# A change to a kernel

A Trainium2 kernel in Tile for eight cores. Each change is traced through the code before it is run; then its result is given, and at the end why.

## The inputs

From the reference program:

~~~python
kernel_name = 'mk_prb_d1_jaxref_r8_c9dc63'
_drawn_inputs = setup_float32
def setup_float32(seed: int=0):
    np.random.seed(seed)
    _w = jnp.asarray
    def _L0_attn_setup():
        import jax, jax.numpy as jnp
        import numpy as np
        HEADS = 16
        SCALE = 8.0
        EPS = 1e-12
        def _l2norm(t):
            n = jnp.sqrt(jnp.sum(t * t, axis=-1, keepdims=True))
            return t / jnp.maximum(n, EPS)
        key = jax.random.key(0)
        k0, k1, k2, k3, k4 = jax.random.split(key, 5)
        b, n, d = (1, 512, 128)
        w_scale = 1.0 / np.sqrt(d)
        return {'x': jax.random.normal(k0, (b, n, d), dtype=jnp.float32), 'Wq': jax.random.normal(k1, (d, d), dtype=jnp.float32) * w_scale, 'Wk': jax.random.normal(k2, (d, d), dtype=jnp.float32) * w_scale, 'Wv': jax.random.normal(k3, (d, d), dtype=jnp.float32) * w_scale, 'Wo': jax.random.normal(k4, (d, d), dtype=jnp.float32) * w_scale}
    _L0_attn_in = _L0_attn_setup()
    def _L0_ffn_setup():
        import jax, jax.numpy as jnp
        import numpy as np
        B, S, H, M, E, K = (4, 256, 128, 512, 8, 2)
        key = jax.random.key(0)
        ks = jax.random.split(key, 6)
        x = jax.random.normal(ks[0], (B, S, H), dtype=jnp.float32)
        Wr = jax.random.normal(ks[1], (E, H), dtype=jnp.float32) * (1.0 / np.sqrt(H))
        W1 = jax.random.normal(ks[2], (E, M, H), dtype=jnp.float32) * np.sqrt(2.0 / (H + M))
        b1 = jax.random.normal(ks[3], (E, M), dtype=jnp.float32) * 1e-06
        W2 = jax.random.normal(ks[4], (E, H, M), dtype=jnp.float32) * np.sqrt(2.0 / (H + M))
        b2 = jax.random.normal(ks[5], (E, H), dtype=jnp.float32) * 1e-06
        return {'x': x, 'Wr': Wr, 'W1': W1, 'b1': b1, 'W2': W2, 'b2': b2}
    _L0_ffn_in = _L0_ffn_setup()
    _d = {'L0_attn_x': _L0_attn_in['x'], 'L0_attn_Wq': _L0_attn_in['Wq'], 'L0_attn_Wk': _L0_attn_in['Wk'], 'L0_attn_Wv': _L0_attn_in['Wv'], 'L0_attn_Wo': _L0_attn_in['Wo'], 'L0_ffn_Wr': _L0_ffn_in['Wr'], 'L0_ffn_W1': _L0_ffn_in['W1'], 'L0_ffn_b1': _L0_ffn_in['b1'], 'L0_ffn_W2': _L0_ffn_in['W2'], 'L0_ffn_b2': _L0_ffn_in['b2']}
    _x0 = _d['L0_attn_x']
    _d['L0_attn_x'] = jax.random.normal(jax.random.fold_in(jax.random.key(0), 1), (16, 512, 128), dtype=_x0.dtype)
    del _x0
    return _d
def setup_float32(seed=0):
    import zlib
    import numpy as np
    out = dict(_drawn_inputs(seed))
    spreads = {}
    factors = {}
    for name, (base, spread) in spreads.items():
        noise = np.random.default_rng([zlib.crc32(name.encode()), seed]).standard_normal(out[name].shape)
        drawn = base * np.exp(spread * noise) if base else spread * noise
        out[name] = jnp.asarray(drawn.astype(out[name].dtype))
    for name, factor in factors.items():
        out[name] = (out[name] * factor).astype(out[name].dtype)
    return out
def setup_inputs():
    return {k: jnp.asarray(v).astype(jnp.bfloat16) for k, v in setup_float32(0).items()}
~~~

## The kernel

This version passes the check below. Parts that the changes do not touch are left out, as marked.

~~~python
import math
from concourse import mybir
import concourse.bass as bass
from concourse.masks import make_identity
BF = mybir.dt.bfloat16
F32 = mybir.dt.float32
U32 = mybir.dt.uint32
I32 = mybir.dt.int32
AF = mybir.ActivationFunctionType
ALU = mybir.AluOpType
AX = mybir.AxisListType
ET = mybir.EngineType
CORES = [list(range(8))]
CAP = 64
def input_shard_spec():
    return {"L0_attn_x": (("core_a", "core_b", "hbm"), None, None)}
def kernel(tc, ins, outs):
    nc = tc.nc
    x = ins["L0_attn_x"]
    W1, b1, W2, b2 = (ins["L0_ffn_" + n] for n in ("W1", "b1", "W2", "b2"))
    out = outs[0][:, :, :]
    with (
# ... lines 23 to 26 left out
        tc.psum_pool(name="pav", bufs=1) as pav,
        tc.psum_pool(name="pm", bufs=2) as pm,
        tc.manual_schedule(engines={ET.PE, ET.Activation, ET.DVE, ET.Pool}),
    ):
        def T(shape, dt, name):
            return cp.tile(shape, dt, name=name)
# ... lines 33 to 46 left out
        nc.sync.dma_start_transpose(xTf[:, :, 0:512], x[0])
        nc.scalar.dma_start(out=x_sb[:, 0:4], in_=xr[:, 0:4])
        nc.sync.dma_start(out=wqkv[:, 2], in_=ins["L0_attn_Wv"][:, :])
        nc.sync.dma_start(out=x_sb[:, 4:8], in_=xr[:, 4:8])
        nc.sync.dma_start_transpose(xTf[:, :, 512:1024], x[1])
        w1f = w1T[:].rearrange("p e c m -> p (e c m)").unsqueeze(1)
        w2f = w2T[:].rearrange("p c e h -> p c (e h)")
        W1r, W2r = W1.rearrange("e m h -> (e m) h"), W2.rearrange("e h m -> (e h) m")
        for i in range(2):
            nc.sync.dma_start_transpose(w1f[:, :, i * 2048:(i + 1) * 2048], W1r[i * 2048:(i + 1) * 2048])
            nc.sync.dma_start_transpose(w2f[:, :, i * 512:(i + 1) * 512], W2r[i * 512:(i + 1) * 512])
        nc.sync.dma_start(out=b1s[:], in_=b1[:, :])
        nc.sync.dma_start(out=wo[:], in_=ins["L0_attn_Wo"][:, :])
        nc.sync.dma_start(out=x2[:], in_=x.rearrange("b (t p k) d -> p (b t) (k d)", p=128, k=2))
        nc.gpsimd.dma_start(out=wr[:], in_=ins["L0_ffn_Wr"][:, :])
        eps = T([128, 1], F32, "eps")
        nc.gpsimd.memset(eps[:], 1e-5)
        ident = T([128, 128], BF, "ident")
        make_identity(nc, ident[:])
        msk = T([128, 16], F32, "msk")
        nc.gpsimd.memset(msk[:], 1.0)
        nc.gpsimd.affine_select(msk[:], msk[:], pattern=[[-8, 16]], compare_op=ALU.is_ge, fill=0.0, base=0, channel_multiplier=1)
        nc.gpsimd.affine_select(msk[:], msk[:], pattern=[[8, 16]], compare_op=ALU.is_ge, fill=0.0, base=7, channel_multiplier=-1)
        mskp = T([128, 16, 2], BF, "mskp")
        nc.gpsimd.tensor_copy(mskp[:], msk[:].unsqueeze(2).to_broadcast([128, 16, 2]))
        va = T([128, 8, 16, 9], BF, "va")
        for b in range(2):
            nc.gpsimd.memset(va[:, b * 4:b * 4 + 4, :, 8:9], 1.0)
        tri = T([128, 128], BF, "tri")
        nc.gpsimd.memset(tri[:], 1.0)
        nc.gpsimd.affine_select(tri[:], tri[:], pattern=[[1, 128]], compare_op=ALU.is_gt, fill=0.0, base=0, channel_multiplier=-1)
        trii = T([128, 128], BF, "trii")
        nc.gpsimd.memset(trii[:], 1.0)
        nc.gpsimd.affine_select(trii[:], trii[:], pattern=[[1, 128]], compare_op=ALU.is_ge, fill=0.0, base=0, channel_multiplier=-1)
        iota8 = T([128, 8], F32, "iota8")
        nc.gpsimd.iota(iota8[:], pattern=[[1, 8]], base=0, channel_multiplier=0, allow_small_or_imprecise_dtypes=True)
        ones1 = T([128, 1], F32, "ones1")
        nc.gpsimd.memset(ones1[:], 1.0)
        iotac = T([128, CAP], BF, "iotac")
        nc.gpsimd.iota(iotac[:], pattern=[[1, CAP]], base=1, channel_multiplier=0, allow_small_or_imprecise_dtypes=True)
        iota256 = T([128, 256], BF, "iota256")
        nc.gpsimd.iota(iota256[:], pattern=[[1, 2], [2, 128]], base=0, channel_multiplier=0, allow_small_or_imprecise_dtypes=True)
        inf = T([128, 8, 8, 2], BF, "inf")
        for par in range(2):
            nc.gpsimd.iota(inf[:, par::2, :, 0], pattern=[[0, 4], [0, 8]], base=128 * par, channel_multiplier=1, allow_small_or_imprecise_dtypes=True)
        rlog = T([128, 8], F32, "rlog")
        wall = T([128, 400], BF, "wall")
        st = T([128, 8, 6], F32, "st")
        mv = T([128, 8, 2], F32, "mv")
        stdx = T([128, 1], F32, "stdx")
        rstd = T([128, 8], F32, "rstd")
        fl = T([128, 8], F32, "fl")
        ss = T([128, 8, 32], F32, "ss")
        rin = T([128, 8, 32], F32, "rin")
        raw = T([128, 4, 384], F32, "raw")
        qx = T([128, 2, 16, 512], BF, "qx")
        qT = T([128, 2, 512], BF, "qT")
        kT = T([128, 2, 512], BF, "kT")
        b1T = T([128, 4, 8], F32, "b1T")
        cent = T([128, 128], BF, "cent")
        comb = T([128, 8, 2, 256], BF, "comb")
        y = T([128, 8, 4, 128], BF, "y")
        gx = T([64, 2, 64], BF, "gx")
        gT = T([128, 4, 2, 128], BF, "gT")
        sinf = T([128, 8, 4, 2], F32, "sinf")
        tokp = T([128, 8, 4, 2], BF, "tokp")
        xn = T([128, 8, 128], BF, "xn")
        disp = T([128, 8, 8, 2, CAP], BF, "disp")
        xs = T([128, 8, 8, CAP], BF, "xs")
        o = T([128, 8, 16, 8], BF, "o")
        gateb = T([128, 8, 8], BF, "gateb")
        own = [T([128, 256], BF, f"own{i}") for i in range(4)]
        acc3 = T([128, 256], F32, "acc3")
        oT3 = [T([128, 2, 128], BF, f"oT3{a}") for a in range(2)]
        every = [T([128, 8, 256], BF, f"every{i}") for i in range(4)]
        for par in range(2):
            nc.gpsimd.memset(disp[:, par::2, :, 1 - par], 0.0)
        nc.gpsimd.memset(b2s[:], 0.0)
        for t in range(8):
            nc.sync.dma_start(out=b2s[8 * t:8 * t + 8], in_=b2[:, :])
        def bnst(*ts):
            for t in ts:
                nc.vector.bn_stats(st[:, t], x_sb[:, t])
        def stats(R):
            for t in range(R.start, R.stop):
                nc.vector.bn_aggr(mv[:, t], st[:, t])
            nc.vector.tensor_scalar(fl[:, R], mv[:, R, 1], 1e-5, 1e-24, op0=ALU.add, op1=ALU.mult)
        def rstd_of(R):
            nc.scalar.activation(rlog[:, R], mv[:, R, 1], AF.Ln, bias=eps[:])
            nc.scalar.activation(rstd[:, R], rlog[:, R], AF.Exp, scale=-0.5)
        def floor(R):
            n = R.stop - R.start
            nc.vector.tensor_tensor(ss[:, R], ss[:, R], fl[:, R].unsqueeze(2).to_broadcast([128, n, 32]), op=ALU.max)
        def masks(b, hs, half=None):
            if half == 0 and len(hs) == 1:
                nc.vector.tensor_scalar(qx[:, b, hs[0], 0:256], qT[:, b, 0:256], msk[:, hs[0]:hs[0] + 1], None, op0=ALU.mult)
                return
            if half is None:
                for h in hs:
                    nc.vector.tensor_scalar(qx[:, b, h], qT[:, b], msk[:, h:h + 1], None, op0=ALU.mult)
                return
            C, n, h0 = slice(half * 256, half * 256 + 256), len(hs), hs[0]
            nc.vector.tensor_tensor(
                qx[:, b, h0:h0 + n, C].rearrange("p h (i k) -> p h i k", k=2),
                qT[:, b, C].rearrange("p (i k) -> p i k", k=2).unsqueeze(1).to_broadcast([128, n, 128, 2]),
                mskp[:, h0:h0 + n].unsqueeze(2).to_broadcast([128, n, 128, 2]), op=ALU.mult)
        wrf = T([8, 128], F32, "wrf")
        wrm = T([8, 1], F32, "wrm")
        wrh = T([8, 2, 128], BF, "wrh")
        def router_w():
            nc.vector.tensor_reduce(wrm[:], wr[:], op=ALU.add, axis=AX.X)
            nc.vector.tensor_scalar(wrm[:], wrm[:], 1.0 / 128.0, None, op0=ALU.mult)
            nc.vector.tensor_scalar(wrf[:], wr[:], wrm[:], None, op0=ALU.subtract)
            nc.vector.tensor_copy(wrh[:, 0], wrf[:])
            nc.vector.tensor_tensor(wrh[:, 1], wrf[:], wrh[:, 0], op=ALU.subtract)
        def router_wT():
            pwr = pm.tile([128, 2, 8], BF, name="pwr", tag="m")
            for i in range(2):
                nc.tensor.transpose(pwr[:, i], wrh[:, i], ident[0:8, 0:8])
            nc.vector.tensor_copy(wall[:, 384:400], pwr[:].rearrange("p a e -> p (a e)"))
        def xn_some(*ts):
            for t in ts:
                nc.gpsimd.tensor_scalar(xn[:, t], x_sb[:, t], mv[:, t, 0:1], rstd[:, t:t + 1], op0=ALU.subtract, op1=ALU.mult)
        def warm(pool, tag, n):
            wt = pool.tile([128, 512], F32, name="wt", tag=tag)
            for _ in range(n):
                nc.tensor.matmul(wt[:], lhsT=xT[:, 0], rhs=xT[:, 0:4].rearrange("p t i -> p (t i)"), start=True, stop=True)
        nc.scalar.preload_act_table_set("natural_log_exp_and_others")
        nc.vector.tensor_scalar(cent[:], ident[:], -1.0 / 128.0, None, op0=ALU.add)
        wf = wqkv[:].rearrange("p a f -> p (a f)")
        pw = pm.tile([128, 256], F32, name="pw", tag="m")
        nc.tensor.matmul(pw[:], lhsT=cent[:], rhs=wf[:, 0:256], start=True, stop=True)
        nc.scalar.copy(wall[:, 0:256], pw[:])
        router_w()
        bnst(0, 1)
        stats(slice(0, 2))
        prs = [pu.tile([128, 2, 256], F32, name="pr", tag="u"), pav.tile([128, 2, 256], F32, name="pr1", tag="av0")]
        sqs = []
        for i in range(2):
            for j in range(2):
                nc.tensor.matmul(prs[i][:, j], lhsT=xT[:, i * 2 + j], rhs=wall[:, 0:256], start=True, stop=True)
            sqs.append(wp.tile([128, 2, 256], F32, name="sq"))
            nc.scalar.activation(sqs[i][:], prs[i][:], AF.Square)
        pwv = pm.tile([128, 128], F32, name="pwv", tag="m")
        nc.tensor.matmul(pwv[:], lhsT=cent[:], rhs=wf[:, 256:384], start=True, stop=True)
        warm(pu, "u", 5)
        nrm = T([128, 4, 32], F32, "nrm")
        def qk_norm(i):
            R = slice(2 * i, 2 * i + 2)
            nc.vector.tensor_reduce(ss[:, R], sqs[i][:].rearrange("p t (h d) -> p t h d", d=8), op=ALU.add, axis=AX.X)
        def qk_rsqrt(i):
            R = slice(2 * i, 2 * i + 2)
            nc.scalar.activation(nrm[:, R], ss[:, R], AF.Ln, scale=2.0 ** 40)
            nc.scalar.activation(rin[:, R], nrm[:, R], AF.Exp, bias=20 * math.log(2.0), scale=-0.5)
# ... lines 201 to 207 left out
        pv = pav.tile([128, 4, 128], F32, name="pv", tag="av1")
        for t in range(4):
            nc.tensor.matmul(pv[:, t], lhsT=xT[:, t], rhs=wall[:, 256:384], start=True, stop=True)
        qk = wp.tile([128, 4, 256], BF, name="qk")
        def qk_half(i):
            for t in (2 * i, 2 * i + 1):
                nc.vector.tensor_tensor(
                    qk[:, t].rearrange("p (h d) -> p h d", d=8),
                    prs[i][:, t % 2].rearrange("p (h d) -> p h d", d=8),
                    rin[:, t].unsqueeze(2).to_broadcast([128, 32, 8]), op=ALU.mult)
        def qk_xpose(i, k_eng):
            pk = pm.tile([128, 2, 128], BF, name="pk", tag="m")
            pqq = pm.tile([128, 2, 128], BF, name="pqq", tag="m")
            for j in range(2):
                nc.tensor.transpose(pqq[:, j], qk[:, 2 * i + j, 0:128], ident[:])
                nc.tensor.transpose(pk[:, j], qk[:, 2 * i + j, 128:256], ident[:])
            C = slice(i * 256, i * 256 + 256)
            nc.vector.tensor_copy(qT[:, 0, C], pqq[:].rearrange("p t i -> p (t i)"))
            k_eng(kT[:, 0, C], pk[:].rearrange("p t i -> p (t i)"))
        def va_copy(*ts):
            for t in ts:
                nc.scalar.activation(va[:, t, :, 0:8], pv[:, t].rearrange("p (h d) -> p h d", d=8), AF.Copy, scale=rstd[:, t:t + 1])
# ... lines 230 to 235 left out
        for h in range(4):
            masks(0, [h], 0)
        va_copy(2, 3)
        xn_some(0, 1, 2, 3)
        def qk_late():
            qk_half(1)
        def qk_late_x():
            qk_xpose(1, nc.vector.tensor_copy)
        def units():
            dg = lambda h0, a: [(h0 + k, it, it) for k in range(4) for it in (a, a + 1)]
            f1 = lambda h0: [(h0 + k, 1, 0) for k in range(8)]
            f2 = [(h, 2, jt) for h in range(16) for jt in (0, 1)]
            f3 = [(h, 3, jt) for h in range(16) for jt in (0, 1, 2)]
            d = lambda h0, it: [(h0 + k, it, it) for k in range(8)]
            c8 = lambda f: [f[i:i + 8] for i in range(0, len(f), 8)]
            y2, y3 = c8(f2), c8(f3)
            return [dg(0, 0), dg(4, 0), f1(0), dg(8, 0), dg(12, 0), f1(8),
                    y2[0], y2[1], d(0, 2), y2[2], d(8, 2), y2[3],
                    y3[0], d(0, 3), y3[1], y3[2], d(8, 3), y3[3], y3[4], y3[5]]
        def qk_exp(b, unit):
            u = pu.tile([128, 8, 128], F32, name="u", tag="u")
            for n, (h, it, jt) in enumerate(unit):
                nc.tensor.matmul(u[:, n], lhsT=kT[:, b, jt * 128:(jt + 1) * 128], rhs=qx[:, b, h, it * 128:(it + 1) * 128], start=True, stop=True)
            E = ep.tile([128, 8, 128], BF, name="E")
            nc.scalar.activation(E[:], u[:], AF.Exp, bias=-8.0, scale=8.0)
            if unit[0][1] == unit[0][2] and not (b == 1 and US.index(unit) in DVE_DIAG):
                nc.gpsimd.affine_select(E[:], E[:], pattern=[[0, 8], [1, 128]], compare_op=ALU.is_ge, fill=0.0, base=0, channel_multiplier=-1)
            return E
        def bank(b, g):
            if (b, g) not in live:
                live[b, g] = pav.tile([128, (288, 144, 208)[g]], F32, name=f"avt{g}", tag=f"av{g % 2}")
                return live[b, g], True
            return live[b, g], False
        def av(b, un, E):
            g = 0 if un < 6 else 1 if un < 12 else 2
            for n, (h, it, jt) in enumerate(US[un]):
                a, new = bank(b, g)
                c = (it * 16 if g == 0 else 0) * 9 + h * 9
                nc.tensor.matmul(a[:, c:c + 9], lhsT=E[:, n], rhs=va[:, b * 4 + jt, h], start=new, stop=(un in (5, 11, 19) and n == 7))
        US = units()
        live = {}
        DVE_DIAG = (3, 4, 8, 10)
        def attn_loop(b, bg, first=None, tail=()):
            Es = {0: first or qk_exp(b, US[0])}
            if first is None:
                masks(0, range(4, 8), 0)
            for n in range(20):
                if n + 1 < 20:
# ... lines 284 to 294 left out
        def attn_norm(b, g):
            its = ((0, 1), (2,), (3,))[g]
            n = len(its)
            a = live[b, g][:, 0:144 * n].rearrange("p (t h d) -> p t h d", t=n, h=16)
            rs = wp.tile([128, 2, 16], F32, name="rs")
            nc.vector.reciprocal(rs[:, 0:n], a[:, :, :, 8])
            for k, it in enumerate(its):
                nc.vector.tensor_tensor(o[:, b * 4 + it], a[:, k, :, 0:8], rs[:, k].unsqueeze(2).to_broadcast([128, 16, 8]), op=ALU.mult)
        sq1 = T([128, 4, 256], F32, "sq1")
        qk1 = T([128, 4, 256], BF, "qk1")
        def proj1(t):
            pr = pav.tile([128, 384], F32, name="prb", tag="av1")
            nc.tensor.matmul(pr[:], lhsT=xT[:, 4 + t], rhs=wall[:, 0:384], start=True, stop=True)
            nc.scalar.copy(raw[:, t], pr[:])
            nc.gpsimd.tensor_tensor(sq1[:, t], raw[:, t, 0:256], raw[:, t, 0:256], op=ALU.mult)
        def b1_reduce(i):
            R = slice(4 + 2 * i, 6 + 2 * i)
            nc.vector.tensor_reduce(ss[:, R], sq1[:, 2 * i:2 * i + 2].rearrange("p t (h d) -> p t h d", d=8), op=ALU.add, axis=AX.X)
            if i == 1:
                floor(slice(4, 8))
        def newton():
            s, r = ss[:, 4:8], rin[:, 4:8]
            h, t1 = (wp.tile([128, 4, 32], F32, name=n) for n in ("nh", "nt"))
            nc.vector.tensor_scalar(r.bitcast(U32), s.bitcast(U32), 1, None, op0=ALU.logical_shift_right)
            nc.vector.tensor_scalar(r.bitcast(U32), r.bitcast(U32), -1.0, float(0x5F3759DF), op0=ALU.mult, op1=ALU.add)
            for _ in range(2):
                nc.vector.tensor_tensor(t1[:], r, r, op=ALU.mult)
                nc.vector.scalar_tensor_tensor(h[:], s, -0.5, t1[:], op0=ALU.mult, op1=ALU.mult)
                nc.vector.scalar_tensor_tensor(r, h[:], 1.5, r, op0=ALU.add, op1=ALU.mult)
        def b1_scale():
            for t in range(4):
                nc.gpsimd.tensor_tensor(qk1[:, t].rearrange("p (h d) -> p h d", d=8), raw[:, t, 0:256].rearrange("p (h d) -> p h d", d=8),
                                        rin[:, 4 + t].unsqueeze(2).to_broadcast([128, 32, 8]), op=ALU.mult)
        def b1_v():
            for t in range(4):
                nc.gpsimd.tensor_scalar(va[:, 4 + t, :, 0:8], raw[:, t, 256:384].rearrange("p (h d) -> p h d", d=8), rstd[:, 4 + t:5 + t], None, op0=ALU.mult)
        qks = {}
        def b1_xpose(i, *ts):
            if i not in qks:
                qks[i] = pav.tile([128, 4, 128], BF, name=f"pqk{i}", tag=f"av{i}")
            for t in ts:
                nc.tensor.transpose(qks[i][:, t], qk1[:, t, i * 128:i * 128 + 128], ident[:])
            if 3 in ts:
                nc.vector.tensor_copy((qT, kT)[i][:, 1], qks[i][:].rearrange("p t i -> p (t i)"))
# ... lines 339 to 346 left out
        def router_logits():
            pl = pm.tile([128, 8, 8], F32, name="pl", tag="m")
            for t in range(8):
                for k in range(2):
                    nc.tensor.matmul(pl[:, t], lhsT=xT[:, t], rhs=wall[:, 384 + 8 * k:392 + 8 * k], start=(k == 0), stop=(k == 1))
            nc.vector.tensor_copy(lg[:], pl[:])
        def router_top():
            for t in range(8):
                nc.vector.max(mx[:, t], lg[:, t])
        def router_top2():
            for t in range(8):
                nc.vector.max_index(ix[:, t], mx[:, t], lg[:, t])
            nc.vector.tensor_copy(ixf[:], ix[:, :, 0:2])
            nc.vector.tensor_tensor(gw[:, 1], mx[:, :, 1], mx[:, :, 0], op=ALU.subtract)
            for k in range(2):
                nc.vector.tensor_tensor(ohs[k][:], iota8[:].unsqueeze(1).to_broadcast([128, 8, 8]), ixf[:, :, k:k + 1].to_broadcast([128, 8, 8]), op=ALU.is_equal)
            nc.vector.tensor_tensor(ohb[:], ohs[0][:], ohs[1][:], op=ALU.add)
        pps = []
        def router_pos():
            pps.append(pm.tile([128, 8, 8], F32, name="ppos", tag="m"))
            nc.tensor.matmul(pps[0][:].rearrange("p t e -> p (t e)"), lhsT=tri[:], rhs=ohb[:].rearrange("p t e -> p (t e)"), start=True, stop=True)
            for k in range(2):
                nc.vector.scalar_tensor_tensor(pos1[:, :, :, k], pps[0][:], 1.0, ohb[:], op0=ALU.add, op1=ALU.mult)
        def router_exp():
            nc.vector.tensor_tensor(gw[:, 1], gw[:, 1], rstd[:], op=ALU.mult)
            nc.scalar.activation(gw[:, 1], gw[:, 1], AF.Exp)
        def router_gate():
            nc.vector.tensor_scalar(gw[:, 0], gw[:, 1], 1.0, None, op0=ALU.add)
            nc.vector.reciprocal(gw[:, 0], gw[:, 0])
            nc.vector.tensor_tensor(gw[:, 1], gw[:, 1], gw[:, 0], op=ALU.mult)
            idx_pos()
            for k in range(2):
                nc.gpsimd.tensor_tensor(ohs[k][:], ohs[k][:], gw[:, k].unsqueeze(2).to_broadcast([128, 8, 8]), op=ALU.mult)
            nc.gpsimd.tensor_tensor(gateb[:], ohs[0][:], ohs[1][:], op=ALU.add)
            nc.gpsimd.tensor_copy(inf[:, :, :, 1], gateb[:])
        pds = {}
        def disp_build(t):
            nc.vector.tensor_tensor(disp[:, t, :, t % 2].rearrange("p e (c k) -> p e c k", k=2), iotac[:].rearrange("p (c k) -> p c k", k=2).unsqueeze(1).to_broadcast([128, 8, CAP // 2, 2]),
                                    pos1[:, t].unsqueeze(2).to_broadcast([128, 8, CAP // 2, 2]), op=ALU.is_equal)
        def disp_mm(t):
            pds[t] = pm.tile([128, 8, CAP], F32, name="pd", tag="m")
            nc.tensor.matmul(pds[t][:], lhsT=xn[:, t], rhs=disp[:, t, :, t % 2], start=True, stop=True)
        def disp_evac(t, copy=nc.vector.tensor_copy):
            copy(xs[:, :, t], pds.pop(t)[:])
        def info(*ts):
            a, new = bank(0, 2)
            pi = a[:, 144:208].rearrange("p (e t k) -> p e t k", e=8, t=4)
            for t in ts:
                for e in range(8):
                    nc.tensor.matmul(pi[:, e, t // 2], lhsT=disp[:, t, e].rearrange("p k c -> p (k c)"), rhs=inf[:, t, e], start=(new and t == ts[0] and e == 0), stop=False)
        def info_evac():
            pi = live[0, 2][:, 144:208].rearrange("p (e t k) -> p e t k", e=8, t=4)
            nc.vector.tensor_copy(sinf[:], pi)
            nc.vector.tensor_copy(tokp[:], pi[:, :, :, 0:1].to_broadcast([128, 8, 4, 2]))
        def b1_bias():
            pb = pm.tile([128, 4, 8], BF, name="pb", tag="m")
            for c in range(4):
                nc.tensor.transpose(pb[:, c], b1s[:, c * 128:(c + 1) * 128], ident[0:8, 0:8])
            nc.vector.tensor_copy(b1T[:], pb[:])
        def gate_T():
            pg = pm.tile([64, 128], BF, name="pg", tag="m")
            nc.tensor.transpose(pg[:], gateb[:].rearrange("p t e -> p (t e)"), ident[:])
            nc.vector.tensor_copy(gx[:].rearrange("r k q -> r q k"), pg[:].rearrange("r (q k) -> r q k", k=2))
            for k in range(2):
                for a in range(2):
                    nc.gpsimd.tensor_tensor(gT[0:64, :, k, a * 64:a * 64 + 64], gx[:, k].unsqueeze(1).to_broadcast([64, 4, 64]),
                                            msk[0:64, a:8:2].unsqueeze(2).to_broadcast([64, 4, 64]), op=ALU.mult)
        def comb_build(tp, h):
            E = slice(4 * h, 4 * h + 4)
            nc.vector.tensor_tensor(
                comb[:, E, tp // 2].rearrange("p e (c k) -> p e c k", k=2),
                iota256[:].rearrange("p (c k) -> p c k", k=2).unsqueeze(1).to_broadcast([128, 4, 128, 2]),
                tokp[:, E, tp].unsqueeze(2).to_broadcast([128, 4, 128, 2]), op=ALU.is_equal)
        hbs, pys = {}, {}
        def up(e, cc):
            if cc == 0:
                hbs[e] = wp.tile([128, 4, 512], BF, name="hb", bufs=3)
            u = pu.tile([128, 2, 512], F32, name="u2", tag="u")
            for ci in range(2):
                nc.tensor.matmul(u[:, ci], lhsT=w1T[:, e, cc * 2 + ci], rhs=xs[:, e].rearrange("p t c -> p (t c)"), start=True, stop=True)
            for ci in range(2):
                c = cc * 2 + ci
                nc.scalar.activation(hbs[e][:, c], u[:, ci], AF.Gelu, bias=b1T[:, c, e:e + 1])
        def down(e, half):
            if half == 0:
                pys[e] = pm.tile([128, 4, 128], F32, name="py", tag="m")
            for tp in (2 * half, 2 * half + 1):
                for c in range(4):
                    nc.tensor.matmul(pys[e][:, tp], lhsT=hbs[e][:, c, tp * 128:(tp + 1) * 128], rhs=w2T[:, c, e], start=(c == 0), stop=(c == 3))
            if half == 1:
                nc.vector.tensor_tensor(y[:, e], pys[e][:], sinf[:, e, :, 1:2].to_broadcast([128, 4, 128]), op=ALU.mult)
                y_store(e)
        oTs, pfs = {}, {}
        def o_xpose(g, pool, tag):
            po = pool.tile([128, 2, 128], BF, name="po", tag=tag)
            for i in range(2):
                nc.tensor.transpose(po[:, i], o[:, 2 * g + i].rearrange("p h d -> p (h d)"), ident[:])
            oTs[g] = wp.tile([128, 2, 128], BF, name="oT")
            for k in range(2):
                nc.vector.tensor_copy(oTs[g][:, k].rearrange("f (a q) -> f a q", a=2), po[:].rearrange("f a (q k) -> f a q k", k=2)[:, :, :, k])
        def combine(g, lo, hi):
            if lo == 0:
                pfs[g] = pm.tile([128, 2, 128], F32, name="pf", tag="m")
            es = range(8) if g in (0, 3) else ()
            mms = [(k, e) for k in range(2) for e in (None, *es)]
            for n, (k, e) in list(enumerate(mms))[lo:hi]:
                l, r = (gT[:, g, k], b2s[:]) if e is None else (comb[:, e, g // 2, k * 128:(k + 1) * 128], y[:, e, g])
                nc.tensor.matmul(pfs[g][:, k], lhsT=l, rhs=r, start=(n == 0), stop=False)
        def o_xpose_half(a):
            po = pav.tile([128, 128], BF, name="po3", tag="av1")
            nc.tensor.transpose(po[:], o[:, 6 + a].rearrange("p h d -> p (h d)"), ident[:])
            nc.vector.tensor_copy(oT3[a][:, :, a * 64:a * 64 + 64], po[:].rearrange("f (q k) -> f k q", k=2))
        def finish_half(a):
            H = slice(a * 64, a * 64 + 64)
            if a == 1:
                pfs[3] = pm.tile([128, 2, 128], F32, name="pf", tag="m")
            for k in range(2):
                nc.tensor.matmul(pfs[3][:, k], lhsT=oT3[a][:, k], rhs=wo[:], start=(a == 1), stop=(a == 1 or k == 1))
            base = x2[:, 3] if a == 0 else acc3[:]
            nc.vector.tensor_tensor(own[3][H], pfs[3][H].rearrange("p k d -> p (k d)"), base[H], op=ALU.add)
            if a == 0:
                L = slice(64, 128)
# ... lines 469 to 473 left out
        def finish(g):
            for k in range(2):
                nc.tensor.matmul(pfs[g][:, k], lhsT=oTs[g][:, k], rhs=wo[:], start=False, stop=(k == 1))
            if g in (1, 2):
                ysum_of(g)
            nc.vector.tensor_tensor(own[g][:], pfs[g][:].rearrange("p k d -> p (k d)"), ysum[g - 1][:] if g in (1, 2) else x2[:, g], op=ALU.add)
            cc.remote_dma_broadcast_einops(every[g][:], own[g][:], remote_sem=cc.sems[g], repeat="R p f -> S p R f")
            cc.wait_inc(cc.sems[g], 16, acquire=[every[g][:]])
            nc.sync.dma_start(out=out.rearrange("(r b) (t p k) d -> b t p r (k d)", b=2, p=128, k=2)[g // 2][g % 2], in_=every[g][:])
        P = lambda f, *a: (lambda: f(*a))
# ... lines 484 to 491 left out
        def idx_pos():
            for k in range(2):
                nc.gpsimd.tensor_tensor(pk8[:, k], ohs[k][:, 2:6], pos1[:, 2:6, :, 0], op=ALU.mult)
        def idx_perm():
            nc.gpsimd.memset(perm[:], 0.0)
            for a in range(2):
                for k in range(2):
                    nc.gpsimd.tensor_copy(perm[:, a, k, 64 * a:64 * a + 64], ident[:].rearrange("p (q k) -> p q k", k=2)[:, :, k])
        def idx_parts():
            G = nc.gpsimd
# ... lines 502 to 507 left out
            for g in range(2):
                G.tensor_scalar(phi[:, :, 2 * g:2 * g + 2], ixf[:, 2 + 2 * g:4 + 2 * g].rearrange("p t k -> p k t"), 2.0, g - 16.0, op0=ALU.mult, op1=ALU.add)
            G.tensor_tensor(phi[:], phi[:], pok[:], op=ALU.mult)
            v = lambda x: x[:].rearrange("p k (g a) -> p a g k", a=2)
            for a in range(2):
                G.tensor_scalar(il[:, a, :, :, 0], v(phi)[:, a], 16.0, None, op0=ALU.add)
                G.tensor_tensor(il[:, a, :, :, 1], v(psl)[:, a], v(pok)[:, a], op=ALU.mult)
        def idx_mm():
            px = pm.tile([128, 2, 2, 2, 2], F32, name="px", tag="m")
            for k in range(2):
                for a in range(2):
                    nc.tensor.matmul(px[:, k].rearrange("p g w h -> p (g w h)"), lhsT=perm[:, a, k], rhs=il[:, a].rearrange("p g w h -> p (g w h)"), start=(a == 0), stop=(a == 1))
            pxs = wp.tile([128, 2, 2, 2, 2], F32, name="pxs")
            nc.vector.tensor_copy(pxs[:], px[:])
            nc.vector.scalar_tensor_tensor(idx[:], pxs[:, :, :, :, 0], 128.0, pxs[:, :, :, :, 1], op0=ALU.mult, op1=ALU.add)
        def y_store(e):
            nc.sync.dma_start(out=yd[e * 256:e * 256 + 256, :].rearrange("(g s) d -> s g d", g=2), in_=y[:, e, 1:3])
        def fetch(g, k):
            for w in range(2):
                nc.gpsimd.indirect_dma_start(out=yg[:, g - 1, w, k], out_offset=None, in_=yd[:, :], in_offset=bass.IndirectOffsetOnAxis(ap=idx[:, k, g - 1, w:w + 1], axis=0))
        def ysum_of(g):
            s = ysum[g - 1]
            nc.vector.tensor_tensor(s[:], yg[:, g - 1, 0].rearrange("p k d -> p (k d)"), yg[:, g - 1, 1].rearrange("p k d -> p (k d)"), op=ALU.add)
            nc.vector.tensor_tensor(s[:], s[:], x2[:, g], op=ALU.add)
        chk = T([128, 8, 32], F32, "chk")
        cnt = T([128, 2], F32, "cnt")
        flag = T([1, 3], I32, "flag")
        def guard_sq():
            for _ in range(2):
                nc.gpsimd.tensor_tensor(chk[:], (ss, chk)[_][:], rin[:], op=ALU.mult)
        def guard():
            nc.vector.tensor_reduce(cnt[:, 1:2], pos1[:, :, :, 0], op=ALU.max, axis=AX.XY)
            nc.vector.tensor_scalar(chk[:], chk[:], 1.05, None, op0=ALU.is_le)
            nc.vector.tensor_scalar(cnt[:, 1:2], cnt[:, 1:2], CAP + 0.5, 256.0, op0=ALU.is_le, op1=ALU.mult)
            nc.vector.tensor_reduce(cnt[:, 0:1], chk[:], op=ALU.add, axis=AX.XY)
        def guard_sum():
            pc = pm.tile([1, 2], F32, name="pc", tag="m")
            nc.tensor.matmul(pc[:], lhsT=ones1[:], rhs=cnt[:], start=True, stop=True)
            nc.vector.tensor_scalar(flag[:, 1:3], pc[:], 256.0 * 128.0 - 0.5, None, op0=ALU.is_lt)
            nc.vector.tensor_reduce(cnt[0:1, 0:1], pc[:], op=ALU.min, axis=AX.X)
            nc.vector.tensor_scalar(flag[:, 0:1], cnt[0:1, 0:1], 256.0 * 128.0 - 0.5, None, op0=ALU.is_lt)
        fw = T([128, 2048], F32, "fw")
        fcn = T([128, 3], F32, "fcn")
        fgate = T([128, 8, 8], F32, "fgate")
        fyc = T([128, 16], F32, "fyc")
        fo = T([128, 4, 128], BF, "fo")
        fb1 = T([128, 512], BF, "fb1")
        nc.sync.dma_start(out=yd[2048:2049, :], in_=b2s[64:65, :])
        kd, vd = (tc.dram_tile([512, 128], BF, name=n) for n in ("kd", "vd"))
        zd = tc.dram_tile([1024, 128], F32, name="zd")
        gp = nc.gpsimd
        qxb = qx[:].rearrange("p b h i -> p (b h i)")
        qxf = qxb.bitcast(F32)
        dsb = disp[:].rearrange("p t e k c -> p (t e k c)")
        dsf = dsb.bitcast(F32)
        rawf = raw[:].rearrange("p t d -> p (t d)")
        za = rawf[:, 0:1024].rearrange("p (t d) -> p t d", t=8)
        oacc, rsum = rawf[:, 1024:1152], rawf[:, 1152:1168]
        fx = sq1[:].rearrange("p t d -> p (t d)").rearrange("p (g d) -> p g d", g=4)
        def tt(out, a, b, op):
            gp.tensor_tensor(out, a, b, op=op)
        def tree_sum(prod, n, out):
            while n > 2:
                n //= 2
                tt(prod[:, :, 0:n], prod[:, :, 0:n], prod[:, :, n:2 * n], ALU.add)
            tt(out, prod[:, :, 0], prod[:, :, 1], ALU.add)
        def tmax(a, b, u, v):
            tt(u, a, b, ALU.subtract)
            gp.tensor_scalar(v, u, 0.0, None, op0=ALU.is_lt)
            gp.tensor_scalar(u, u, 0.0, None, op0=ALU.is_ge)
            tt(v, v, b, ALU.mult)
            tt(u, u, a, ALU.mult)
            tt(a, u, v, ALU.add)
        def bcast_rows(dram2d):
            return dram2d.rearrange("a b -> (a b)").unsqueeze(0).to_broadcast([128, dram2d.shape[0] * dram2d.shape[1]])
        def true_max():
            KEYS = 32
            fwb = fw[:].bitcast(BF)
            for b in range(2):
# ... lines 587 to 590 left out
                for it in range(4):
# ... lines 592 to 596 left out
                    for c in range(n // KEYS):
                        R = slice(c * KEYS, c * KEYS + KEYS)
# ... lines 599 to 626 left out
                    for c in range(n // KEYS):
                        R = slice(c * KEYS, c * KEYS + KEYS)
# ... lines 629 to 646 left out
        def over_capacity():
            A = (0.0705230784, 0.0422820123, 0.0092705272, 0.0001520143, 0.0002765672, 0.0000430638)
            gp.tensor_scalar(fgate[:], pos1[:, :, :, 0], CAP + 0.5, None, op0=ALU.is_ge)
            tt(fgate[:], fgate[:], gateb[:], ALU.mult)
            h3 = fw[:].rearrange("p (t m) -> p t m", t=4)
            z, p, a, r = (qxf[:, i * 2048:i * 2048 + 2048] for i in range(4))
            for e in range(8):
                gp.dma_start(out=fb1[:], in_=bcast_rows(b1[e:e + 1, :]))
                for b in range(2):
# ... lines 656 to 664 left out
                    tt(a, a, r, ALU.add)
                    gp.tensor_scalar(z, a, math.sqrt(0.5), 10.0, op0=ALU.mult, op1=ALU.min)
                    gp.tensor_scalar(p, z, A[5], None, op0=ALU.mult)
                    for i in (4, 3, 2, 1, 0):
                        gp.tensor_scalar(p, p, A[i], None, op0=ALU.add)
                        tt(p, p, z, ALU.mult)
                    gp.tensor_scalar(p, p, 1.0, None, op0=ALU.add)
                    tt(p, p, fcn[:, 2:3].to_broadcast([128, 2048]), ALU.pow)
                    tt(a, a, p, ALU.mult)
                    gp.tensor_scalar(a, a, 0.5, None, op0=ALU.mult)
                    tt(fw[:], r, a, ALU.subtract)
                    pr = qxf.rearrange("p (h m) -> p h m", m=512)
                    for h0 in range(0, 128, 16):
                        gp.dma_start(out=dsb, in_=bcast_rows(W2[e, h0:h0 + 16, :]))
                        for t in range(4):
                            tt(pr, dsb.rearrange("p (h m) -> p h m", m=512), h3[:, t].unsqueeze(1).to_broadcast([128, 16, 512]), ALU.mult)
                            tree_sum(pr, 512, fyc[:])
                            gp.tensor_scalar(fyc[:], fyc[:], fgate[:, 4 * b + t, e:e + 1], None, op0=ALU.mult)
                            tt(za[:, 4 * b + t, h0:h0 + 16], za[:, 4 * b + t, h0:h0 + 16], fyc[:], ALU.add)
        POOL = (ET.Pool,)
        regs = []
        def guard_load():
            regs.append(nc.values_load(flag[0:1, 0:1], engines=POOL, min_val=0, max_val=1))
        def guarded():
            with tc.If(regs[0]):
                gp.memset(za, 0.0)
                for i, c in enumerate((math.e, -1.0, -16.0)):
                    gp.memset(fcn[:, i:i + 1], c)
                with tc.If(nc.values_load(flag[0:1, 1:2], engines=POOL, min_val=0, max_val=1)):
                    true_max()
                with tc.If(nc.values_load(flag[0:1, 2:3], engines=POOL, min_val=0, max_val=1)):
                    over_capacity()
                gp.dma_start(out=zd[:, :].rearrange("(t p) d -> p t d", p=128), in_=za)
                gp.dma_start(out=fx, in_=zd[:, :].rearrange("(g p k) d -> p g (k d)", p=128, k=2))
                tt(x2[:], x2[:], fx, ALU.add)
        def stats1():
            bnst(4, 5, 6, 7)
            stats(slice(4, 8))
        def zeros():
            nc.gpsimd.memset(gT[:], 0.0)
            for a in range(2):
                nc.gpsimd.memset(oT3[a][:], 0.0)
        bg0 = {
            0: [P(masks, 0, range(8, 12), 0), qk_late, router_wT],
            1: [P(masks, 0, range(12, 16), 0), router_logits, P(proj1, 0)],
            2: [qk_late_x, P(masks, 0, range(0, 4), 1), P(proj1, 1)],
            3: [P(masks, 0, range(4, 8), 1), router_top, P(proj1, 2)],
            4: [router_top2, P(proj1, 3)],
            5: [stats1],
            6: [P(masks, 0, range(8, 12), 1)],
            7: [router_pos, P(masks, 0, range(12, 16), 1), P(rstd_of, slice(4, 8)), P(xn_some, 4)],
            8: [P(disp_build, 0), router_exp, P(disp_build, 1), P(xn_some, 5)],
            9: [P(disp_mm, 0), P(disp_build, 2), router_gate],
            10: [P(disp_mm, 1), P(disp_evac, 0), P(disp_build, 3), P(xn_some, 6)],
            11: [P(disp_mm, 2), P(disp_evac, 1), P(disp_build, 4), P(xn_some, 7)],
            12: [P(disp_mm, 3), P(disp_evac, 2), P(disp_build, 5)],
            13: [P(disp_mm, 4), P(disp_evac, 3), P(attn_norm, 0, 0), P(disp_build, 6), b1_v],
            14: [P(disp_mm, 5), P(disp_evac, 4), P(disp_build, 7)],
            15: [P(disp_mm, 6), P(disp_evac, 5), zeros, idx_perm],
            16: [P(disp_mm, 7), P(disp_evac, 6), b1_bias, P(b1_reduce, 0)],
            17: [P(disp_evac, 7), P(b1_reduce, 1), P(info, 0)],
            18: [newton, P(info, 1), P(attn_norm, 0, 1)],
            19: [guard_sq, b1_scale, P(info, 2, 3)],
        }
        attn_loop(0, bg0, tail=([P(up, 0, 0)], [P(up, 0, 1), P(info, 4, 5, 6, 7)]))
        info_evac()
        guard()
        attn_norm(0, 2)
        for k in range(4):
            nc.vector.tensor_copy(every[k][:, 0, 0:1], (o[:, 3, 15, 7:8], o[:, 3, 15, 7:8], w1T[:, 7, 3, 127:128], w2T[:, 3, 7, 127:128])[k])
        mid = {
            (1, 1): [guard_sum, guard_load, guarded, idx_parts],
            (2, 0): [gate_T, P(comb_build, 0, 0)],
            (3, 0): [P(comb_build, 0, 1)],
            (4, 0): [P(b1_xpose, 0, 0, 1)],
            (4, 1): [P(b1_xpose, 0, 2, 3), P(masks, 1, range(0, 2))],
            (5, 0): [P(b1_xpose, 1, 0, 1)],
            (5, 1): [P(b1_xpose, 1, 2, 3), P(masks, 1, range(2, 6))],
            (6, 0): [idx_mm],
            (6, 1): [P(masks, 1, range(6, 10))],
            (7, 1): [P(masks, 1, range(10, 14))],
        }
        for e in range(1, 8):
            for c2 in range(2):
                up(e, c2)
                down(e - 1, c2)
                for f in mid.get((e, c2), ()):
                    f()
        first1 = qk_exp(1, US[0])
        down(7, 0)
        down(7, 1)
        with tc.collective(replica_groups=CORES, shared_outs=[t[:] for t in every], sems=5) as cc:
            bg1 = {
                0: [P(o_xpose, 0, pm, "m"), P(masks, 1, range(14, 16))],
                1: [P(combine, 0, 0, 4), P(fetch, 1, 0), P(fetch, 1, 1)],
                2: [P(comb_build, 3, 0), P(combine, 0, 4, 8), P(fetch, 2, 0), P(fetch, 2, 1)],
                3: [P(combine, 0, 8, 13)],
                4: [P(comb_build, 3, 1), P(combine, 0, 13, 18)],
                5: [P(finish, 0), P(o_xpose, 1, pm, "m")],
                6: [P(combine, 3, 0, 3)],
                7: [P(combine, 3, 3, 6)],
                8: [P(attn_norm, 1, 0), P(combine, 3, 6, 9)],
                9: [P(combine, 3, 9, 10)],
                10: [P(o_xpose, 2, pm, "m"), P(combine, 3, 10, 12)],
                11: [P(combine, 1, 0, 2), P(finish, 1)],
                12: [P(combine, 3, 12, 15)],
                13: [P(combine, 2, 0, 2), P(finish, 2)],
                14: [P(attn_norm, 1, 1), P(combine, 3, 15, 18)],
                15: [P(o_xpose_half, 0)],
                16: [P(finish_half, 0)],
            }
            attn_loop(1, bg1, first=first1)
            attn_norm(1, 2)
            o_xpose_half(1)
            finish_half(1)
~~~

## The check

Each version is built for the chip and then run in the instruction-level simulator with its race detector on. The run must end, and the outputs must be finite and agree with the reference within bounds. A version can fail by a data race, a semaphore race, a deadlock, NaN or inf, wrong values, a read of memory that it has not written, or a refusal by the build. The simulator fills memory that was never written with NaN and refuses most reads of bytes that still belong to an earlier tile. Tile gives a tile its slot at its first write; tiles of one tag take their slots in the order in which the code first writes them, while other ready work may be reordered; a deadlock over slots is found when the kernel is built. The race detector takes semaphore waits and drains, with what follows from them, as order. Queue order serves between TensorE's matmuls and transposes, except in the row-tile case below; on another engine it does not order a compute instruction's write after an earlier compute instruction's read, whatever the distance. It also counts as data races, when nothing orders them, two engines on one PSUM bank and 32-partition quadrant, reads included; two matmuls from different row tiles of one tiling mode into one bank and quadrant; and two Pool instructions in which different Q7 cores both read or both write the same 16 partitions, the cores being counted from each operand's start partition. A wait on an engine's compute instruction covers its earlier compute instructions. Most reads of SBUF or PSUM bytes last written under another tensor's name are refused, padding included.

## Change 1, to the kernel above

~~~diff
--- before.py
+++ after.py
@@ -80,7 +80,7 @@
         nc.gpsimd.affine_select(trii[:], trii[:], pattern=[[1, 128]], compare_op=ALU.is_ge, fill=0.0, base=0, channel_multiplier=-1)
         iota8 = T([128, 8], F32, "iota8")
         nc.gpsimd.iota(iota8[:], pattern=[[1, 8]], base=0, channel_multiplier=0, allow_small_or_imprecise_dtypes=True)
-        ones1 = T([128, 1], F32, "ones1")
+        ones1 = T([128, 128], F32, "ones1")
         nc.gpsimd.memset(ones1[:], 1.0)
         iotac = T([128, CAP], BF, "iotac")
         nc.gpsimd.iota(iotac[:], pattern=[[1, CAP]], base=1, channel_multiplier=0, allow_small_or_imprecise_dtypes=True)
@@ -114,7 +114,8 @@
         disp = T([128, 8, 8, 2, CAP], BF, "disp")
         xs = T([128, 8, 8, CAP], BF, "xs")
         o = T([128, 8, 16, 8], BF, "o")
-        gateb = T([128, 8, 8], BF, "gateb")
+        gatep = T([128, 16, 8], BF, "gatep")
+        gateb = gatep[:, 0:8]
         own = [T([128, 256], BF, f"own{i}") for i in range(4)]
         acc3 = T([128, 256], F32, "acc3")
         oT3 = [T([128, 2, 128], BF, f"oT3{a}") for a in range(2)]
@@ -404,9 +405,9 @@
                 nc.tensor.transpose(pb[:, c], b1s[:, c * 128:(c + 1) * 128], ident[0:8, 0:8])
             nc.vector.tensor_copy(b1T[:], pb[:])
         def gate_T():
-            pg = pm.tile([64, 128], BF, name="pg", tag="m")
-            nc.tensor.transpose(pg[:], gateb[:].rearrange("p t e -> p (t e)"), ident[:])
-            nc.vector.tensor_copy(gx[:].rearrange("r k q -> r q k"), pg[:].rearrange("r (q k) -> r q k", k=2))
+            pg = pm.tile([128, 128], BF, name="pg", tag="m")
+            nc.tensor.transpose(pg[:], gatep[:].rearrange("p t e -> p (t e)"), ident[:])
+            nc.vector.tensor_copy(gx[:].rearrange("r k q -> r q k"), pg[0:64].rearrange("r (q k) -> r q k", k=2))
             for k in range(2):
                 for a in range(2):
                     nc.gpsimd.tensor_tensor(gT[0:64, :, k, a * 64:a * 64 + 64], gx[:, k].unsqueeze(1).to_broadcast([64, 4, 64]),
@@ -541,10 +542,10 @@
             nc.vector.tensor_scalar(cnt[:, 1:2], cnt[:, 1:2], CAP + 0.5, 256.0, op0=ALU.is_le, op1=ALU.mult)
             nc.vector.tensor_reduce(cnt[:, 0:1], chk[:], op=ALU.add, axis=AX.XY)
         def guard_sum():
-            pc = pm.tile([1, 2], F32, name="pc", tag="m")
+            pc = pm.tile([128, 2], F32, name="pc", tag="m")
             nc.tensor.matmul(pc[:], lhsT=ones1[:], rhs=cnt[:], start=True, stop=True)
-            nc.vector.tensor_scalar(flag[:, 1:3], pc[:], 256.0 * 128.0 - 0.5, None, op0=ALU.is_lt)
-            nc.vector.tensor_reduce(cnt[0:1, 0:1], pc[:], op=ALU.min, axis=AX.X)
+            nc.vector.tensor_scalar(flag[:, 1:3], pc[0:1], 256.0 * 128.0 - 0.5, None, op0=ALU.is_lt)
+            nc.vector.tensor_reduce(cnt[0:1, 0:1], pc[0:1], op=ALU.min, axis=AX.X)
             nc.vector.tensor_scalar(flag[:, 0:1], cnt[0:1, 0:1], 256.0 * 128.0 - 0.5, None, op0=ALU.is_lt)
         fw = T([128, 2048], F32, "fw")
         fcn = T([128, 3], F32, "fcn")
@@ -702,6 +703,7 @@
             stats(slice(4, 8))
         def zeros():
             nc.gpsimd.memset(gT[:], 0.0)
+            nc.gpsimd.memset(gatep[:, 8:16], 0.0)
             for a in range(2):
                 nc.gpsimd.memset(oT3[a][:], 0.0)
         bg0 = {
@@ -711,17 +713,17 @@
             3: [P(masks, 0, range(4, 8), 1), router_top, P(proj1, 2)],
             4: [router_top2, P(proj1, 3)],
             5: [stats1],
-            6: [P(masks, 0, range(8, 12), 1)],
+            6: [b1_bias, P(masks, 0, range(8, 12), 1)],
             7: [router_pos, P(masks, 0, range(12, 16), 1), P(rstd_of, slice(4, 8)), P(xn_some, 4)],
             8: [P(disp_build, 0), router_exp, P(disp_build, 1), P(xn_some, 5)],
             9: [P(disp_mm, 0), P(disp_build, 2), router_gate],
             10: [P(disp_mm, 1), P(disp_evac, 0), P(disp_build, 3), P(xn_some, 6)],
             11: [P(disp_mm, 2), P(disp_evac, 1), P(disp_build, 4), P(xn_some, 7)],
             12: [P(disp_mm, 3), P(disp_evac, 2), P(disp_build, 5)],
-            13: [P(disp_mm, 4), P(disp_evac, 3), P(attn_norm, 0, 0), P(disp_build, 6), b1_v],
+            13: [P(disp_mm, 4), P(disp_evac, 3), P(disp_build, 6), b1_v],
             14: [P(disp_mm, 5), P(disp_evac, 4), P(disp_build, 7)],
             15: [P(disp_mm, 6), P(disp_evac, 5), zeros, idx_perm],
-            16: [P(disp_mm, 7), P(disp_evac, 6), b1_bias, P(b1_reduce, 0)],
+            16: [P(disp_mm, 7), P(disp_evac, 6), P(b1_reduce, 0)],
             17: [P(disp_evac, 7), P(b1_reduce, 1), P(info, 0)],
             18: [newton, P(info, 1), P(attn_norm, 0, 1)],
             19: [guard_sq, b1_scale, P(info, 2, 3)],
@@ -733,6 +735,7 @@
         for k in range(4):
             nc.vector.tensor_copy(every[k][:, 0, 0:1], (o[:, 3, 15, 7:8], o[:, 3, 15, 7:8], w1T[:, 7, 3, 127:128], w2T[:, 3, 7, 127:128])[k])
         mid = {
+            (1, 0): [P(attn_norm, 0, 0)],
             (1, 1): [guard_sum, guard_load, guarded, idx_parts],
             (2, 0): [gate_T, P(comb_build, 0, 0)],
             (3, 0): [P(comb_build, 0, 1)],
~~~

### Trace

1. The hunks, in order.
 - `ones1` goes from [128, 1] to [128, 128] F32, filled by the Pool memset.
 - `gateb` becomes the slice `gatep[:, 0:8]` of a new [128, 16, 8] BF tile.
 - `gate_T`: `pg` (pm, tag "m") becomes [128, 128]; the transpose takes all of `gatep`; the copy reads `pg[0:64]`.
 - `guard_sum`: `pc` (tag "m") becomes [128, 2]; two DVE reads take `pc[0:1]`.
 - `zeros` gains a Pool memset of `gatep[:, 8:16]`.
 - bg0: `b1_bias` moves from entry 16 to entry 6; `P(attn_norm, 0, 0)` leaves entry 13.
 - `mid` gains `(1, 0): [P(attn_norm, 0, 0)]`. That touches `live[0, 0]`, a pav tile of tag "av0", `rs` and `o`.

2. `ones1` and `pc`. Is the wider matmul legal? `lhsT=ones1[:]` is K=128, M=128 and `rhs=cnt[:]` is K=128, N=2, so the output is 128 partitions by 2 fp32, 8 bytes of one bank. The memset covers all of `ones1[:]`. Both columns of `cnt` are written in `guard()`, which is called before `guard_sum`. Each output row holds the same column sums, so `pc[0:1]` has the old values, and `flag[:, 1:3]` is [1, 2] from [1, 2]. The reads lie in the partitions the matmul wrote. Values are unchanged.

3. `gatep`. Who writes each half before the transpose? `router_gate` (bg0 entry 9) writes `gateb[:]`, columns 0:8, on Pool. `zeros` (entry 15) writes 8:16 on Pool. `gate_T` is in mid `(2, 0)`, after the whole of `attn_loop(0, ...)`. Both writes are under the tile's own name, and both precede the read, with Tile's tracked dependency from Pool to PE. The rearrange gives 16*8 = 128 columns; the output is [128, 128] BF, 256 bytes, with unit step and even count, the form in which the Trainium skill says every transposed element lands at its own address. Row t*8+e for t below 8 is rows 0 to 63, so `pg[0:64]` is the old `pg`. The other readers, `inf[:, :, :, 1]` and `fgate`, still see [128, 8, 8].

4. Space. The growth is 480 bytes for `ones1`, whose 4 bytes were padded to 32 before, and 128 for `gatep` per partition. The pools are partly in lines left out, so the total cannot be formed; the growth is small.

5. `b1_bias` at entry 6. Its `pb` takes tag "m" with bufs=2. Before it come `pl` at entry 1 (read by `lg`'s copy at once) and `pk`, `pqq` at entry 2 (each read inside `qk_xpose`). After it comes `ppos` at entry 7. `pb` is read by `nc.vector.tensor_copy(b1T[:], pb[:])` in the same function, so its slot can be freed before any later user needs it. `b1s` is filled by a sync DMA issued near the start, and the transposes wait for it through the tracked dependency. First use of `b1T` is `up(0, 0)` in the tail, later still. The move of `b1_bias` closes.

6. The move of `attn_norm(0, 0)`. The tile it reads comes from `live[b, g] = pav.tile(..., tag=f"av{g % 2}")`: for g=0 the tag is "av0", for g=1 "av1", for g=2 "av0" again. The pool is `tc.psum_pool(name="pav", bufs=1)`, so "av0" has one slot. `avt0` and `avt2` of batch 0 must follow each other in it.

7. When is `avt2` first written? `info` does `a, new = bank(0, 2)` and its matmul writes `pi`, a view of that tile. `info(0)` is in bg0 entry 17, and `info(1)`, `info(2, 3)` and the tail's `info(4, 5, 6, 7)` follow. Parts of `attn_loop`'s body are left out, so the exact trip at which `av` for unit 12 first calls `bank(0, 2)` is not visible. What is visible is enough: after the loop, `info_evac()` reads `live[0, 2]` by key and `attn_norm(0, 2)` reads it again, so the tile was created and written before them.

8. Does anything free `avt0` by then? In the earlier code its last readers were the reciprocal and the two multiplies of `attn_norm(0, 0)` at entry 13. Now they stand in mid `(1, 0)`, traced after `up(1, 0)` and `down(0, 0)`, hence after `attn_loop(0, ...)`, `info_evac()`, `guard()` and `attn_norm(0, 2)`. The release of `avt0` depends on all of its accessors, these late ones included.

9. Follow the waits. The first write of `avt2` on PE needs the "av0" slot, so it waits for the moved `nc.vector.reciprocal(rs[:, 0:n], a[:, :, :, 8])` and multiplies on DVE. Under `manual_schedule` with `ET.DVE` listed, DVE keeps the code's order, in which `nc.vector.tensor_copy(sinf[:], pi)` of `info_evac` stands earlier. That copy needs the info matmuls into `avt2`. So PE waits on DVE, and DVE waits on PE: a cycle.

10. Could a reordering on DVE escape it? The `rs` tiles are of one tag and are first written in code order: `attn_norm(0, 1)`, `attn_norm(0, 2)`, then the moved `attn_norm(0, 0)`. The second reads `avt2`, so the third's first write of `rs` cannot go before a read of `avt2`. The cycle remains. Could `avt2` be written ahead of `avt0`? Tiles of one tag are first written in code order, and `av` units 0 to 5 write `avt0` first. No escape is left.

11. The later users of `av0`, such as `b1_xpose(0, ...)` in mid `(4, 0)`, come after mid `(1, 0)` and add nothing. `o[:, 0:2]`, the result of the moved norm, is first needed by `o_xpose(0, ...)` in bg1 entry 0, so data order there would be fine.

12. Weighing: the widened operands, the zero half and the moved `b1_bias` give no fault. The single slot of "av0" gives a cycle on every schedule: `avt2` needs `avt0` released, and the release needs work that stands behind readers of `avt2`. Such a slot deadlock is found when the kernel is built, before any value is computed. The forecast is a deadlock.

Verdict before the run: it deadlocks (chance of passing: 2 in 100).

### Result

The version deadlocked.

~~~text
concourse.bass_interp.DeadlockException: Deadlock detected!
Tile avt2_760 (needed by I-761, InstMatmult from kernel.py::275) is waiting for a slot of tag 'av0' of pool 'pav' (bufs=1); all of that tag's slots are held by avt0_429.
If the tiles on a line above must be live at the same time, raise bufs= for their tag or give some of them another tag.
Core 0, ins I-762, InstMatmult from kernel.py::275 deadlocked waiting for instruction I-761, InstMatmult from kernel.py::275 to start in instruction I-762
Core 0, ins I-763, InstMatmult from kernel.py::275 deadlocked waiting for instruction I-762, InstMatmult from kernel.py::275 to start in instruction I-763
Core 0, ins I-768, InstMatmult from kernel.py::275 deadlocked waiting for instruction I-766, InstMatmult from kernels/tile_own_6
~~~

## Trying a fix

Steps 8 and 9 found this: `avt2_760`, needed by matmul I-761, waits for `avt0_429`, which holds the one 'av0' slot until the norm in mid `(1, 0)`. The repair tried here releases `avt0` ahead of readers of `avt2`; entry 13 is the place that passed.

~~~diff
--- before.py
+++ after.py
@@ -721,5 +721,5 @@
             11: [P(disp_mm, 2), P(disp_evac, 1), P(disp_build, 4), P(xn_some, 7)],
             12: [P(disp_mm, 3), P(disp_evac, 2), P(disp_build, 5)],
-            13: [P(disp_mm, 4), P(disp_evac, 3), P(disp_build, 6), b1_v],
+            13: [P(disp_mm, 4), P(disp_evac, 3), P(attn_norm, 0, 0), P(disp_build, 6), b1_v],
             14: [P(disp_mm, 5), P(disp_evac, 4), P(disp_build, 7)],
             15: [P(disp_mm, 6), P(disp_evac, 5), zeros, idx_perm],
@@ -736,5 +736,4 @@
             nc.vector.tensor_copy(every[k][:, 0, 0:1], (o[:, 3, 15, 7:8], o[:, 3, 15, 7:8], w1T[:, 7, 3, 127:128], w2T[:, 3, 7, 127:128])[k])
         mid = {
-            (1, 0): [P(attn_norm, 0, 0)],
             (1, 1): [guard_sum, guard_load, guarded, idx_parts],
             (2, 0): [gate_T, P(comb_build, 0, 0)],
~~~

At entry 13 the norm's reads of `avt0` stand before `info_evac` on DVE, so the slot passes to `avt2` as in the passing kernel. The earlier `b1_bias`, the wide `gatep` and `pg`, and the wide `ones1` and `pc` stay. The risk is a fault in these that the deadlock hid, such as the order of tag "m"; it looks harmless, so a pass is likely. Chance of passing: 93 in 100.

The patched version passed the check.

The run confirms that the cycle is gone with the norm back in bg0 entry 13, and that the rest of the change passes with it; the patched version was not run on a chip. The patch cures the fault for the check and adds no order beyond the first kernel's. It gives up the later place of `attn_norm(0, 0)`, and with it that part of the change. The widened tiles and the early `b1_bias` were tested only together.

## Why change 1 failed

Tile hands a slot on only when every access to the tile that holds it is done, because a tile's release depends on all its accessors. With `bufs=1` and the tag `f"av{g % 2}"`, batch 0's g=0 and g=2 share one slot. Before the change, the norm of g=0 stood in bg0 entry 13, ahead of `info_evac()` and `attn_norm(0, 2)` on DVE, so its reads waited for nothing that reads `avt2`.

On a chip. The build stops while the instructions are being ordered, so no program exists and nothing reaches a chip.

The trace in hindsight. The forecast was right. Steps 6 to 9 decided it, and they hold. Step 7 left open the trip at which `avt2` is first written, since part of `attn_loop` is left out; the cycle does not depend on it. Step 9 rests on DVE keeping code order under `manual_schedule`; step 10 argues the same from the order of the `rs` tiles, whose pool line is left out. The patched version keeps the widened `ones1`, `pg` and `pc`, the zero half of `gatep` and the early `b1_bias`, and passes, which agrees with steps 2 to 5.

To carry over. When the last read of a tile is moved later, find the tile that takes over its slot, which with `bufs=1` is the next of its tag. Check that nothing the moved read must wait for, directly or through other instructions, needs that next tile; where an engine keeps code order, this includes the instructions that stand on it before the read or before anything the read waits for.
